# A change to a kernel

A Trainium2 kernel in Tile. Each change is traced through the code before it is run; then its result is given, and at the end why.

## The inputs

From the reference program:

~~~python
kernel_name = 'mk_gnn_ffn_d1_gnn_r8_0ffe34'
~~~

The reference program's inputs, by name, type and shape:

~~~text
x: float32 [6250, 256]
src: int32 [100000]
dst: int32 [100000]
L0_gnn_W: float32 [256, 256]
L0_gnn_att_src: float32 [8, 32]
L0_gnn_att_dst: float32 [8, 32]
L0_gnn_bias: float32 [256]
L0_gnn_ln_scale: float32 [256]
L0_gnn_ln_bias: float32 [256]
L0_ffn_W_gat: float32 [256, 16]
L0_ffn_att_src: float32 [4, 4]
L0_ffn_att_dst: float32 [4, 4]
L0_ffn_b_gat: float32 [16]
L0_ffn_ln_gamma: float32 [16]
L0_ffn_ln_beta: float32 [16]
L0_ffn_W1: float32 [4, 256, 512]
L0_ffn_b1: float32 [4, 512]
L0_ffn_W2: float32 [4, 512, 256]
L0_ffn_b2: float32 [4, 256]
L0_ffn_edge_index: int32 [2, 131072]
~~~

## The kernel

This version passes the check below. Parts that the changes do not touch are left out, as marked.

~~~python
import math
from contextlib import ExitStack
import concourse.bass as bass
import concourse.tile as tile
from concourse import mybir
from concourse._compat import with_exitstack
from concourse.masks import make_identity
F32 = mybir.dt.float32
F16 = mybir.dt.float16
BF = mybir.dt.bfloat16
I32 = mybir.dt.int32
I16 = mybir.dt.int16
AF = mybir.ActivationFunctionType
OP = mybir.AluOpType
AX = mybir.AxisListType
P = 128
N = 6250
NT = 49
D = 256
BIG = 1.0e30
OOB = 1048576.0
EPS = 1e-5
WS = 256.0
TB = 7
HOLD = 44
ZP = 3
KP = 35
KM = 2
KT = 1
BT = 3, 8, 12, 13, 13
NS = 20
YA = 4
XD = 0
XB = 7
YG = 5
SB = 3
NB = 4
NBB = 3
YBB = 5
LE = 3
SF = 16
LP = 6
LB = 0
PST = 1
GP = 7
ZLAG = 2
FAR = 64
S0 = 80
SG = 20
RG = 30
EG = 2, 0
EF = 1, 0
def raw(t, off, ap):
    return bass.AP(tensor=t.tensor, offset=t.offset + off, ap=ap)
def ioff(ap):
    return bass.IndirectOffsetOnAxis(ap=ap, axis=0)
class Phase:
    def __init__(self, name, nch, heads, ch, ends, cut=None, split=False):
# ... lines 59 to 67 left out
        self.split = split
        self.cut = nch if cut is None else cut
        self.groups, self.tiles = [], []
        for lo, hi in ((0, self.cut), (self.cut, nch)):
            c0 = lo
            while c0 < hi:
                n = self.g if hi - c0 > ends[0] * self.g else self.g // 2 if hi - c0 > ends[1] * self.g else self.g // 4
                n = min(n - c0 % n, hi - c0)
                self.groups.append((c0, n))
                c0 += n
            n = ((hi - lo - 1) % 127 + 32) // 32 * 32 - 1 if hi - lo > 127 else hi - lo
            while lo < hi:
                self.tiles.append((lo, min(n, hi - lo)))
                lo += n
                n = 127
        self.q7 = len(self.tiles)
        self.nm = sum(c0 < self.cut for c0, _ in self.tiles)
class K:
    def __init__(self, ctx, tc, a, out):
        self.ctx, self.tc, self.nc, self.a, self.out = ctx, tc, tc.nc, a, out
        self.const = ctx.enter_context(tc.tile_pool(name="const", bufs=1))
        self.dram = ctx.enter_context(tc.tile_pool(name="dram", bufs=1, space=bass.MemoryType.DRAM))
        self.misc = ctx.enter_context(tc.tile_pool(name="misc", bufs=3, space=bass.MemoryType.PSUM))
    def ps(self, name="m"):
        return self.misc.tile([P, 512], F32, tag="misc", name=name)
    def constants(self):
        nc, c = self.nc, self.const
        nc.scalar.preload_act_table_set("natural_log_exp_and_others")
        self.ident = c.tile([P, P], F32, name="ident")
        make_identity(nc, self.ident)
        self.iota = c.tile([P, P], F32, name="iota")
        nc.gpsimd.iota(self.iota, pattern=[[1, P]], base=0, channel_multiplier=0,
                       allow_small_or_imprecise_dtypes=True)
        self.iota_b = c.tile([P, P], BF, name="iota_b")
        nc.vector.tensor_copy(self.iota_b, self.iota)
        self.diff = diff = self.ec.tile([P, P], F32, name="diff")
        nc.gpsimd.iota(diff, pattern=[[1, P]], base=0, channel_multiplier=-1,
                       allow_small_or_imprecise_dtypes=True)
        self.sd = self.ec.tile([P, 2, P], BF, name="sd")
        self.su = self.ec.tile([P, 2, P], F32, name="su")
        for t, i, v in ((self.sd, 0, 1), (self.sd, 1, 1 - P), (self.su, 0, -1), (self.su, 1, P - 1)):
            nc.vector.tensor_scalar(t[:, i, :], diff, float(v), None, op0=OP.is_equal)
        self.node = c.tile([P, 2, NT], F32, name="node")
        nc.gpsimd.iota(self.node, pattern=[[FAR * P, 2], [P, NT]], base=0, channel_multiplier=1,
                       allow_small_or_imprecise_dtypes=True)
        self.iota16 = self.ec.tile([P, SB * P], I16, name="iota16")
        nc.gpsimd.iota(self.iota16, pattern=[[1, SB * P]], base=0, channel_multiplier=0)
        self.crow = self.ec.tile([8, P], F32, name="crows")
        nc.gpsimd.iota(self.crow, pattern=[[P, P]], base=-P, channel_multiplier=P * P,
                       allow_small_or_imprecise_dtypes=True)
        self.plus = c.tile([P, 1], F32, name="plus1")
        nc.vector.memset(self.plus, 1.0)
        self.none = c.tile([P, 1], F32, name="minus1")
        nc.vector.memset(self.none, -1.0)
    def expander(self, ph, tmp):
        nc = self.nc
        w = P * ph.h
        t = tmp.tile([P, P, ph.h], F32, tag="S0", name=f"expf{ph.n}")
        nc.gpsimd.iota(t, pattern=[[1, P], [0, ph.h]], base=0, channel_multiplier=-1,
                       allow_small_or_imprecise_dtypes=True)
        ph.exp = ph.pool.tile([P, w], BF, name=f"exp{ph.n}")
        nc.vector.tensor_scalar(ph.exp, t.rearrange("p a b -> p (a b)"), 0.0, None, op0=OP.is_equal)
    def structure(self, ph, dstf, srcf, tmp):
        nc, c, q = self.nc, self.const, ph.q
        n = ph.n
        if ph.split:
            ph.start = self.starts_matmul(ph, dstf, tmp)
        else:
            ph.start = self.starts_gather(ph, dstf, tmp)
        iota_q = self.iota[:, None, :].to_broadcast([P, q, P])
        iss = tmp.tile([P, q, P], F32, tag="S5", name=f"iss{n}")
        nc.vector.tensor_tensor(iss[:, :, 1:], dstf[:, :, 1:], dstf[:, :, : P - 1], op=OP.not_equal)
        nc.vector.memset(iss[:, :, 0:1], 1.0)
        ph.pen = ph.pool.tile([P, q, P + 1], BF, name=f"pen{n}")
# ... lines 142 to 144 left out
        seg = tmp.tile([P, q, P], F32, tag="S1", name=f"seg{n}")
        for i in range(q):
            nc.vector.tensor_tensor_scan(seg[:, i, :], iss[:, i, :], iss[:, i, :], 0.0, OP.max, OP.max)
        if ph.split:
            ph.segT = ph.pool.tile([P, q * P], BF, name=f"segT{n}")
        ph.srcT = ph.pool.tile([P, q * P], I32, name=f"srcT{n}")
        for src, dst in ((srcf, ph.srcT),) + (((seg, ph.segT),) if ph.split else ()):
            for i0 in range(0, q, 4):
                m = min(4, q - i0)
                pt = self.psr.tile([P, 512], F32, tag="srt", name="trn")
# ... lines 155 to 158 left out
        cols = tmp.tile([P, 3, q], F32, tag="cols", name=f"cols{n}")
# ... lines 160 to 162 left out
        ph.hidx = ph.pool.tile([P, q], I32, name=f"hidx{n}")
        nc.vector.tensor_scalar(ph.hidx, dstf[:, :, 0], float(N - 1), None, op0=OP.min)
        st, pn = ph.start(0)
        ph.ne = c.tile([P, NT], F32, name=f"ne{n}")
        nc.vector.tensor_tensor(ph.ne, pn[:, :NT], st[:, :NT], op=OP.is_gt)
        ph.aidx = c.tile([P, NT], I32, name=f"aidx{n}")
        nc.vector.tensor_tensor(ph.aidx, st[:, :NT], ph.ne, op=OP.mult)
        ph.used = c.tile([P, 1], I32, name=f"used{n}")
        nc.vector.tensor_copy(ph.used, st[:, NT - 1:NT])
        nc.vector.scalar_tensor_tensor(st[:, :NT], ph.ne, -OOB, st[:, :NT], op0=OP.mult, op1=OP.add)
        ph.zidx = ph.pool.tile([P, NT], I32, name=f"zidx{n}")
        nc.vector.tensor_scalar(ph.zidx, st[:, :NT], OOB, None, op0=OP.add)
        if ph.split:
            st, pn = ph.start(1)
            ph.mult = c.tile([P, NT], F32, name=f"mult{n}")
# ... lines 178 to 180 left out
    def squares(self, ph, tmp):
        nc, q, n = self.nc, ph.q, ph.n
        ph.SQ = self.dram.tile([5, q * P * P], BF, name=f"SQ{n}")
        def parts(x, hi, lo, m, tag):
            i = tmp.tile(m, I32, tag=tag[0], name="sqi")
            j = tmp.tile(m, I32, tag=tag[1], name="sqj")
            nc.vector.tensor_tensor(i, x, x, op=OP.mult)
            nc.vector.tensor_single_scalar(j, i, P - 1, op=OP.bitwise_and)
            nc.scalar.copy(lo, j)
            nc.vector.tensor_single_scalar(i, i, 16383 - (P - 1), op=OP.bitwise_and)
            nc.scalar.copy(hi, i)
        rq = [tmp.tile([P, q, P], BF, tag=t, name=f"rq{n}") for t in ("S0", "S2", "S5", "efsrc")]
# ... lines 193 to 197 left out
        row = tmp.tile([1, 5, P], BF, tag="cnt", name=f"sqr{n}")
# ... lines 199 to 201 left out
        rd = self.dram.tile([5, P], BF, name=f"sqd{n}")
        nc.sync.dma_start(rd.rearrange("(o s) e -> o s e", o=1), row)
        ph.sqr = ph.pool.tile([5, P], BF, name=f"sqc{n}")
        nc.sync.dma_start(ph.sqr, rd)
    def starts_matmul(self, ph, dstf, tmp):
        nc, q, n = self.nc, ph.q, ph.n
        hl = tmp.tile([P, q, 2, P], BF, tag="S2", name=f"hl{n}")
        di = tmp.tile([P, q, P], I32, tag="S3", name=f"di{n}")
        d2 = tmp.tile([P, q, P], I32, tag="S4", name=f"dj{n}")
# ... lines 211 to 215 left out
        rd = tmp.tile([P, q, 2, P + 1], BF, tag="S0", name=f"rd{n}")
        nc.vector.memset(rd[:, :, 0, 0:1], 1.0)
        nc.vector.memset(rd[:, :, 1, 0:1], 0.0)
        for i in range(q):
            pr = self.psr.tile([P, 512], F32, tag="srt", name="prev")
# ... lines 221 to 228 left out
    def starts_gather(self, ph, dstf, tmp):
        nc, q, n = self.nc, ph.q, ph.n
        rows = self.dram.tile([q * P, P], F32, name=f"dst{n}")
        nc.sync.dma_start(rows.rearrange("(q p) e -> p q e", p=P), dstf)
        hi = tmp.tile([P, 2, q], I32, tag="c7", name=f"hi{n}")
        hb = tmp.tile([P, 2, q], BF, name=f"hb{n}")
# ... lines 235 to 238 left out
        ol = tmp.tile([P, q, P], BF, tag="S2", name=f"ol{n}")
        oh = tmp.tile([P, q, NT], BF, tag="S4", name=f"oh{n}")
# ... lines 241 to 243 left out
        ph_ = self.pst.tile([P, 512], F32, tag="pst", name="hist")
        for i in range(q):
            nc.tensor.matmul(ph_[:, :NT], lhsT=ol[:, i, :], rhs=oh[:, i, :], start=(i == 0), stop=(i == q - 1))
        hs = tmp.tile([P, 2, NT], F32, tag="none", name=f"hs{n}")
        nc.vector.tensor_copy(hs[:, 0, :], ph_[:, :NT])
        up = tmp.tile([P, 2, P], F32, tag="S0", name=f"up{n}")
        nc.vector.memset(up[:, 0, :], 1.0)
        nc.vector.tensor_scalar(up[:, 1, :], self.diff, 0.0, None, op0=OP.is_gt)
        pc = self.pst.tile([P, 512], F32, tag="pst", name="smaller")
        for j in range(2):
            nc.tensor.matmul(pc[:, j * NT:(j + 1) * NT], lhsT=up[:, j, :], rhs=hs[:, 0, :], start=True, stop=True)
        ct = tmp.tile([P, 2, NT], F32, tag="less", name=f"ct{n}")
# ... lines 256 to 260 left out
        ci = tmp.tile([P, NT], I32, tag="zh", name=f"ci{n}")
        nc.vector.tensor_copy(ci, ct[:, 1, :])
        st = tmp.tile([P, NT + 1], F32, tag="st", name=f"st{n}")
        nc.vector.memset(st[:, NT:], 0.0)
        cnt = tmp.tile([P, NT], F32, tag="cnt", name=f"cnt{n}")
        for k in range(NT):
            r = tmp.tile([P, P], F32, tag="ind", name="crows", bufs=16)
# ... lines 268 to 273 left out
    def successors(self, st):
        nc = self.nc
        pn = self.psr.tile([P, 512], F32, tag="srt", name="next")
        nc.tensor.matmul(pn[:, :NT], lhsT=self.su[:, 0, :], rhs=st[:, :NT], start=True, stop=False)
        nc.tensor.matmul(pn[:, :NT], lhsT=self.su[:, 1, :], rhs=st[:, 1:], start=False, stop=True)
        return pn
    def starts(self, ph, half, rd, dstf, tmp):
        nc, q, n = self.nc, ph.q, f"{ph.n}{half}"
        st = tmp.tile([P, NT + 1], F32, tag="st", name=f"st{n}")
        nc.vector.memset(st[:, NT:], 0.0)
        cnt = tmp.tile([P, NT], F32, tag="cnt", name=f"cnt{n}")
        for k0 in range(0, NT, SB):
            m = min(SB, NT - k0)
            ind = [tmp.tile([P, SB * P], BF, tag="ind", name=f"ind{n}", bufs=16) for _ in range(q)]
# ... lines 288 to 290 left out
            pr = (self.psr.tile([P, 512], F32, tag="srt", name="rows") if k0 // SB % 2 else
                  self.pst.tile([P, 512], F32, tag="pst", name="rows"))
# ... lines 293 to 298 left out
            for j in range(m):
                less = tmp.tile([P, P], F32, tag="less", name="less")
# ... lines 301 to 307 left out
    def chains(self, ph, cols, tmp):
        nc, c, q, n = self.nc, self.const, ph.q, ph.n
        L = q * P
        W = L + 4
        hd = self.dram.tile([3, W], F32, name=f"hd{n}")
        for i in range(3):
            nc.sync.dma_start(raw(hd, i * W + 2, [[1, P], [P, q]]), cols[:, i, :])
        padding = tmp.tile([1, 3, 2], F32, tag="padding", name=f"padding{n}")
# ... lines 316 to 319 left out
        h3 = tmp.tile([q, 3, P], F32, tag="S2", name=f"h3{n}")
        l3 = tmp.tile([q, 3, P], F32, tag="S3", name=f"l3{n}")
        sl = tmp.tile([q, 2, P], F32, tag="S4", name=f"sl{n}")
# ... lines 323 to 334 left out
        crow = tmp.tile([q, P], F32, tag="S5", name=f"crow{n}")
# ... lines 336 to 340 left out
        sd = self.dram.tile([q, 2, P], F32, name=f"sd{n}")
        nc.sync.dma_start(sd, sl)
        srow = [tmp.tile([1, L], F32, tag=f"S{i}", name=f"srow{i}{n}") for i in range(2)]
# ... lines 344 to 347 left out
        LP = ph.tiles[-1][0] + P + 1
        WP = max(LP, L) + 1
        hvd = self.dram.tile([3, WP], F32, name=f"hvd{n}")
# ... lines 351 to 353 left out
        none = tmp.tile([1, 3, WP - L], F32, tag="none", name=f"none{n}")
# ... lines 355 to 359 left out
        c7 = tmp.tile([P, 3, ph.q7], F32, tag="c7", name=f"c7{n}")
        hrow = tmp.tile([P, ph.q7, P], F32, tag="S0", name=f"hrow{n}")
        runs = []
        for i, (c0, _) in enumerate(ph.tiles):
            if runs and c0 == ph.tiles[i - 1][0] + 127:
                runs[-1][1] += 1
            else:
                runs.append([i, 1])
        for lo, m in runs:
            o = ph.tiles[lo][0]
# ... lines 370 to 382 left out
        ph.gidx = ph.pool.tile([P, ph.q7], I32, name=f"gidx{n}")
        ph.sidx = ph.pool.tile([P, ph.q7], I32, name=f"sidx{n}")
        nc.vector.tensor_copy(ph.gidx, c7[:, 1, :])
        nc.vector.tensor_copy(ph.sidx, c7[:, 2, :])
        hvr = tmp.tile([P, ph.q7], F32, tag="hvr", name=f"hvr{n}")
        nc.vector.scalar_tensor_tensor(hvr, c7[:, 0, :], 0.0, c7[:, 0, :], op0=OP.is_ge, op1=OP.add)
        nc.vector.tensor_scalar(hvr, hvr, 1.0, None, op0=OP.subtract)
        ph.L = ph.pool.tile([P, ph.q7, P], F32, name=f"L{n}")
        nc.vector.tensor_tensor(ph.L, hrow, hvr[:, :, None].to_broadcast([P, ph.q7, P]), op=OP.is_equal)
        ph.pc = ph.pool.tile([ph.h, ph.q7, P + 1], BF, name=f"pc{n}")
# ... lines 393 to 398 left out
    def zinit(self, ph, tmp):
        nc = self.nc
        rows = ph.nch * P
        ph.Z = self.dram.tile([rows, ph.h], F32, name=f"Z{ph.n}")
        ph.Zh = self.dram.tile([ph.q * P, ph.h], F32, name=f"Zh{ph.n}")
        ph.P = self.dram.tile([rows, ph.w2], F32, name=f"P{ph.n}")
        tot = rows * ph.h // P
        big = tmp.tile([P, 512], F32, tag="S4", name="bigneg")
# ... lines 407 to 411 left out
    def pinit(self, ph, tmp, anchors):
        nc = self.nc
        zc = tmp.tile([P, 512], F32, name="zeros")
        nc.vector.memset(zc, 0.0)
        tot = (ph.nch - ph.cut) * ph.w2
        zp = ph.P[ph.cut * P:, :].rearrange("(p a) w -> p (a w)", p=P)
        for i, o in enumerate(range(0, tot, 512)):
            m = min(512, tot - o)
            with self.tc.issue_after(anchors[i % len(anchors)][1]):
                nc.scalar.dma_start(zp[:, o:o + m], zc[:, :m])
    def zfill(self, ph, adst, ks, before):
        nc = self.nc
        for k in ks:
            s = nc.gpsimd.indirect_dma_start(
                out=ph.Z[:, :], out_offset=ioff(ph.zidx[:, k:k + 1]), in_=adst[:, k, :],
                in_offset=None, bounds_check=ph.nch * P - 1, oob_is_err=False)
            for o in before:
                self.tc.declare_no_dep(s.ins, o.ins, reason="rows of other nodes")
            before.append(s)
    def zheads(self, ph, adtab, tmp):
        nc = self.nc
        zh = tmp.tile([P, ph.q, ph.h], F32, tag="zh", name=f"zh{ph.n}")
        for i in range(ph.q):
            nc.gpsimd.indirect_dma_start(
                out=zh[:, i, :], out_offset=None, in_=adtab[:, :], in_offset=ioff(ph.hidx[:, i:i + 1]),
                bounds_check=N - 1, oob_is_err=False)
        nc.sync.dma_start(ph.Zh.rearrange("(q p) h -> p q h", p=P), zh)
    def group(self, ph, gi, table, gp, wp):
        nc, H, C, F = self.nc, ph.h, ph.c, ph.f
        c0, n = ph.groups[gi]
        R = n * H
        qi, cc = c0 // P, c0 % P
        hg = ph.g // 2
        ga = [gp.tile([P, hg, ph.w2], F32, tag="ga", name="ga") for _ in range(0, n, hg)]
        parts = [(x, i * hg, min(n - i * hg, hg)) for i, x in enumerate(ga)]
        for i in range(n):
            pool = nc.gpsimd.indirect_dma_start(
                out=ga[i // hg][:, i % hg, :ph.w1], out_offset=None, in_=table[:, :],
                in_offset=ioff(ph.srcT[:, c0 + i:c0 + i + 1]), bounds_check=N - 1, oob_is_err=False)
        zl = wp.tile([P, ph.g, H], F32, tag="zl", name="zl")
        nc.sync.dma_start(zl[1:, :n, :], ph.Z.rearrange("(c e) h -> e c h", e=P)[1:, c0:c0 + n, :])
        nc.sync.dma_start(zl[0:1, :n, :], ph.Zh.rearrange("(o c) h -> o c h", o=1)[:, c0:c0 + n, :])
        asr = wp.tile([P, ph.g, H], F32, tag="asr", name="asr")
# ... lines 455 to 457 left out
        if not ph.split:
            sq = wp.tile([5, ph.g * P], BF, tag="sq", name="sq")
# ... lines 460 to 466 left out
        pe = wp.tile([P, P + 1], F32, tag="pe", name="pe")
        act = nc.scalar.copy(pe[:R], pen)
        t = wp.tile([P, 4, P], F32, tag="t", name="t")
# ... lines 470 to 477 left out
        wm = wp.tile([P, 2, P], F32, tag="wm", name="wm")
# ... lines 479 to 487 left out
    def group_sums(self, ph, state, wp, rp, sub, per_bank, banks=(), first=None):
        nc, H, C, F = self.nc, ph.h, ph.c, ph.f
        c0, n, ga, sq = state
        for s0 in range(0, n, sub):
# ... lines 492 to 497 left out
            if ph.split:
                gb = wp.tile([P, 3, sub, ph.w2], BF, tag="gb", name="gb", bufs=32 // sub)
# ... lines 500 to 504 left out
            M = wp.tile([P, sub, P], BF if ph.split else F32, tag="M", name="M", bufs=32 // sub if ph.split else 2)
# ... lines 506 to 509 left out
            else:
                pd = self.md.tile([P, sub, P], F32, tag="md", name="md")
# ... lines 512 to 515 left out
            ob = wp.tile([P, sub, ph.w2], F32, tag="ob", name="ob", bufs=32 // sub if ph.split else 2)
            for b0 in range(0, m, per_bank):
                mb = min(per_bank, m - b0)
                turn = b0 // per_bank % (2 + len(banks))
                if turn < 2:
                    po = rp.tile([P, 512], F32, tag="po", name="po")
                else:
                    po = banks[turn - 2][0].tile([P, 512], F32, tag=banks[turn - 2][1], name="po")
# ... lines 524 to 532 left out
    def carry_rows(self, ph, q, prev, cp, end=None):
# ... lines 534 to 536 left out
        r0 = cp.tile([P, ph.w2], F32, tag="r0", name="r0")
# ... lines 538 to 545 left out
    def carry(self, ph, q, r0, cp):
# ... lines 547 to 549 left out
        m0 = cp.tile([H, 3, P], F32, tag="m0", name="m0")
# ... lines 551 to 558 left out
        sc = cp.tile([P, 2, H], F32, tag="sc", name="sc")
# ... lines 560 to 563 left out
        g = cp.tile([P, ph.w2], F32, tag="g", name="g")
# ... lines 565 to 567 left out
    def carry_gather(self, ph, q, cp):
        nc = self.nc
        rows = sum(ph.tiles[q]) * P
        ag = cp.tile([P, ph.w2], F32, tag="ag", name="ag")
        nc.gpsimd.indirect_dma_start(
            out=ag, out_offset=None, in_=ph.P[:rows, :], in_offset=ioff(ph.gidx[:, q:q + 1]),
            bounds_check=rows - 1, oob_is_err=False)
        return ag
    def carry_add(self, ph, g, ag, cp):
        nc, H = self.nc, ph.h
        e = cp.tile([P, 3, H], F32, tag="e", name="e")
        nc.vector.tensor_tensor(e[:, 0, :], ag[:, ph.w1:], g[:, ph.w1:], op=OP.max)
        nc.vector.tensor_tensor(e[:, 1, :], ag[:, ph.w1:], e[:, 0, :], op=OP.subtract)
        nc.vector.tensor_tensor(e[:, 2, :], g[:, ph.w1:], e[:, 0, :], op=OP.subtract)
        nc.scalar.activation(e[:, 1:, :], e[:, 1:, :], AF.Exp)
        gs = cp.tile([P, ph.w2], F32, tag="gs", name="gs")
        self.scale_rows(ph, ag, e[:, 1, :])
        self.scale_rows(ph, g, e[:, 2, :], gs)
        nc.vector.tensor_tensor(ag[:, :ph.w1], ag[:, :ph.w1], gs[:, :ph.w1], op=OP.add)
        nc.vector.tensor_copy(ag[:, ph.w1:], e[:, 0, :])
    def carry_put(self, ph, q, ag):
        rows = sum(ph.tiles[q]) * P
        self.nc.gpsimd.indirect_dma_start(
            out=ph.P[:rows, :], out_offset=ioff(ph.sidx[:, q:q + 1]), in_=ag, in_offset=None,
            bounds_check=rows - 1, oob_is_err=False)
    def after(self, instructions):
        st = ExitStack()
        for i in instructions:
            st.enter_context(self.tc.issue_after(i))
        return st
# ... lines 598 to 607 left out
            def rest():
                with self.tc.If(ph.reach > ph.cut * P):
                    list(self.some(ph, table, gp, wp, rp, cp, sub, per_bank,
                                   range(ng, len(ph.groups)), range(nm, ph.q7), []))
# ... lines 612 to 647 left out
    def scale_rows(self, ph, x, s, out=None):
        nc, H, C, F = self.nc, ph.h, ph.c, ph.f
        out = x if out is None else out
        nc.vector.tensor_tensor(out[:, :F].rearrange("p (h c) -> p h c", h=H),
                                x[:, :F].rearrange("p (h c) -> p h c", h=H),
                                s[:, :, None].to_broadcast([P, H, C]), op=OP.mult)
        nc.vector.tensor_tensor(out[:, F:ph.w1], x[:, F:ph.w1], s, op=OP.mult)
    def rstd(self, out, var, tmp, tag, scale=1.0):
        nc = self.nc
        n = var.shape[-1]
        v = tmp.tile([P, 3, n], F32, tag=f"rs{tag}{n}", name="rs", bufs=2)
        x, y, t = (v[:, i, :n] for i in range(3))
        nc.vector.tensor_scalar(x, var, scale, EPS, op0=OP.mult, op1=OP.add)
        nc.scalar.activation(t, x, AF.Ln)
        nc.scalar.activation(y, t, AF.Exp, scale=-0.5)
        nc.vector.tensor_tensor(t, y, y, op=OP.mult)
        nc.vector.scalar_tensor_tensor(t, t, -0.5, x, op0=OP.mult, op1=OP.mult)
        nc.vector.scalar_tensor_tensor(out, t, 1.5, y, op0=OP.add, op1=OP.mult)
    def load_rows(self, eng, tile_, src, k0, m, cols):
        full = m if (k0 + m) * P <= N else m - 1
        if full:
            eng.dma_start(tile_[:, :full, :], src[k0 * P:(k0 + full) * P, :].rearrange("(k p) d -> p k d", p=P))
        if full < m:
            r = N - (k0 + full) * P
            eng.dma_start(tile_[:r, full, :], src[(k0 + full) * P:N, :])
    def store_rows(self, dst, tile_, k0, m, eng=None):
        eng = eng or self.nc.sync
        full = m if (k0 + m) * P <= N else m - 1
        if full:
            eng.dma_start(dst[k0 * P:(k0 + full) * P, :].rearrange("(k p) d -> p k d", p=P), tile_[:, :full, :])
        if full < m:
            r = N - (k0 + full) * P
            eng.dma_start(dst[(k0 + full) * P:N, :], tile_[:r, full, :])
    def phase0(self, ph, p0, rp):
        nc, a, c = self.nc, self.a, self.const
        H = 8
        wc = self.ec.tile([P, 2, D + 2 * H], F32, name="wc")
        nc.scalar.dma_start(wc[:, :, :D], a["L0_gnn_W"].rearrange("(k p) d -> p k d", p=P))
        att = p0.tile([P, 2, D], F32, name="att")
        for i, nm in enumerate(("L0_gnn_att_src", "L0_gnn_att_dst")):
            nc.scalar.dma_start(att[:, i, :], raw(a[nm], 0, [[0, P], [1, D]]))
        wa = p0.tile([P, 2, D], F32, name="wa")
# ... lines 690 to 693 left out
        self.T1 = self.dram.tile([N, D + H], F32, name="T1")
        self.AD1 = self.dram.tile([N, H], F32, name="AD1")
        self.ad1 = self.ec.tile([P, NT, H], F32, name="ad1")
        self.mv = self.ec.tile([P, NT, 2], F32, name="mv")
        self.rs = self.ec.tile([P, NT], F32, name="rs0")
        self.nmr = self.ec.tile([P, NT], F32, name="nmr")
        self.XN = self.dram.tile([NT * P, D], F32, name="XN")
# ... lines 701 to 703 left out
    def phase0_rows(self, b, p0, rp, wc):
        nc, a, H = self.nc, self.a, 8
        k0 = b * TB
        x = p0.tile([P, TB, D], F32, tag="x", name="x", bufs=2)
# ... lines 708 to 710 left out
        st = p0.tile([P, TB, 6], F32, tag="st6", name="st6", bufs=2)
# ... lines 712 to 718 left out
        for i0 in range(0, TB, 2):
            m = min(2, TB - i0)
            pt = self.ps("xT")
            xn = p0.tile([P, 2, D], F32, tag="xn", name="xn", bufs=3)
# ... lines 723 to 731 left out
            xT = p0.tile([P, 4, P], F32, tag="xnT", name="xnT", bufs=3)
            nc.scalar.copy(xT[:, :2 * m].rearrange("p a b -> p (a b)"), pt[:, :2 * m * P])
            for i in range(m):
                k = k0 + i0 + i
                po = rp.tile([P, 512], F32, tag="po", name="po")
# ... lines 737 to 739 left out
                t = p0.tile([P, D + 2 * H], F32, tag="t1", name="t1", bufs=4)
# ... lines 741 to 744 left out
    def bcast(self, name, m, pool=None):
        t = (pool or self.const).tile([P, m], F32, name=f"bc_{name}")
        self.nc.scalar.dma_start(t, raw(self.a[name], 0, [[0, P], [1, m]]))
        return t
    def residuals(self, p, anchors):
        nc, a = self.nc, self.a
        lb = self.bcast("L0_gnn_ln_bias", D, self.ec)
        g = p.tile([1, D], F32, tag="rx", name="gbias")
        gs = p.tile([1, 3, D], BF, tag="ro", name="gparts")
# ... lines 754 to 759 left out
        self.GB = self.dram.tile([3, D], BF, name="GB")
        nc.scalar.dma_start(self.GB.rearrange("(o s) d -> o s d", o=1), gs)
        self.XB = self.dram.tile([NT * P, D], F32, name="XB")
        for k in range(0, NT, 2):
            m = min(2, NT - k)
            with self.tc.issue_after(anchors[2 + k * RG // NT][0]):
                x = p.tile([P, 2, D], F32, tag="rx" if k % 4 else "ro", name="rx")
# ... lines 767 to 769 left out
                nc.vector.tensor_tensor(x[:, :m], x[:, :m], lb[:, None, :].to_broadcast([P, m, D]), op=OP.add)
                nc.sync.dma_start(self.XB[k * P:(k + m) * P, :].rearrange("(k p) d -> p k d", p=P), x[:, :m])
    def gnn_edges(self, ph, tmp):
        nc, a = self.nc, self.a
        out = []
        E = a["dst"].shape[0]
        full = E // P
        fq = full // P
        for nm, pad in (("dst", 8191), ("src", 0)):
            ti = tmp.tile([P, ph.q, P], I32, tag="S3" if nm == "dst" else "S1", name=f"ei{nm}")
# ... lines 780 to 787 left out
            tf = tmp.tile([P, ph.q, P], F32, tag=f"ef{nm}", name=f"ef{nm}")
            if nm == "src":
                nc.vector.tensor_scalar(tf, ti, float(N - 1), None, op0=OP.min)
            else:
                nc.vector.tensor_scalar(tf, ti, 8191.0, None, op0=OP.min)
            out.append(tf)
        return out
    def sort_edges(self, ph, tmp, sp, out, anchors):
        nc, a = self.nc, self.a
        ei = a["L0_ffn_edge_index"]
        T = 1024
        pi = sp.tile([P, 1], I32, name="pi")
        nc.gpsimd.iota(pi, pattern=[[0, 1]], base=0, channel_multiplier=1)
        bit = sp.tile([P, 8], I32, name="bit")
# ... lines 802 to 805 left out
        sgn = sp.tile([P, 9], F32, name="sgn")
        nc.vector.tensor_scalar(sgn[:, :8], bit, -2.0, 1.0, op0=OP.mult, op1=OP.add)
        chg = sp.tile([P, 8], F32, name="chg")
        nc.vector.tensor_copy(chg[:, 0:1], sgn[:, 0:1])
        nc.vector.tensor_tensor(chg[:, 1:8], sgn[:, 1:8], sgn[:, 0:7], op=OP.mult)
        def buf(nm):
            return sp.tile([P, T], F32, tag="key", name=nm, bufs=2)
        steps = [0]
        def step(x, j, flip=False):
            steps[0] += 1
            if steps[0] <= S0:
                with self.tc.issue_after(self.early):
                    return step_(x, j, flip)
            with self.tc.issue_after(anchors[1 + (steps[0] - S0) * SG // (153 - S0)][0]):
                return step_(x, j, flip)
        def step_(x, j, flip):
            y = buf("y")
            xv = x.rearrange("p (n w d) -> p n w d", w=2, d=j)
            yv = y.rearrange("p (n w d) -> p n w d", w=2, d=j)
            lo, hi, oh = xv[:, :, 0, :], xv[:, :, 1, :], yv[:, :, 1, :]
            if flip:
                hi, oh = hi[:, :, ::-1], oh[:, :, ::-1]
            nc.vector.tensor_tensor(yv[:, :, 0, :], lo, hi, op=OP.min)
            nc.vector.tensor_tensor(oh, lo, hi, op=OP.max)
            return y
        x = buf("x0")
        e2 = ei.rearrange("s (p t) -> s p t", p=P)
        for t in range(0, T, 512):
            k = x[:, t:t + 512].bitcast(I32)
            si = sp.tile([P, 512], I32, tag="rx", name="si")
            di = sp.tile([P, 512], I32, tag="ro", name="dii")
# ... lines 837 to 854 left out
        for s in range(1, 8):
            y = buf("ys")
            nc.vector.tensor_scalar(y, x, chg[:, s:s + 1], None, op0=OP.mult)
            x = self.flip_pt(y, buf, sp)
# ... lines 859 to 867 left out
        kd = self.dram.tile([P, T], F32, name="keys")
        nc.sync.dma_start(kd, x)
        kt = tmp.tile([P, ph.q, P], F32, tag="S0", name="kt")
        nc.sync.dma_start(kt, kd.rearrange("a t -> (a t)").rearrange("(q p e) -> p q e", p=P, e=P))
        ki = kt.bitcast(I32)
        kj = tmp.tile([P, ph.q, P], I32, tag="S1", name="kj")
        nc.vector.tensor_single_scalar(kj, ki, 13, op=OP.logical_shift_right)
        nc.vector.tensor_single_scalar(kj, kj, 16383, op=OP.bitwise_and)
        tf = tmp.tile([P, ph.q, P], F32, tag="efdst", name="sdst")
        nc.vector.tensor_copy(tf, kj)
        out.append(tf)
        kj2 = tmp.tile([P, ph.q, P], I32, tag="S2", name="kj2")
        nc.vector.tensor_single_scalar(kj2, ki, 8191, op=OP.bitwise_and)
        tf = tmp.tile([P, ph.q, P], F32, tag="efsrc", name="ssrc")
        nc.vector.tensor_copy(tf, kj2)
        out.append(tf)
    def flip_pt(self, x, buf, sp):
        nc = self.nc
        y = buf("yt")
        for h in range(2):
            pt = self.psr.tile([P, 512], F32, tag="srt", name="srt")
            for b in range(4):
                o = (h * 4 + b) * P
                nc.tensor.transpose(pt[:, b * P:(b + 1) * P], x[:, o:o + P], self.ident)
            nc.scalar.copy(y[:, h * 512:(h + 1) * 512], pt)
        return y
    def weights(self, wp, anchors):
        nc, a, c = self.nc, self.a, self.const
        self.wd = self.dram.tile([8, P, 2, 1024], F16, name="wd")
        self.b1 = c.tile([P, 4, 4], F32, name="b1")
        nc.scalar.dma_start(self.b1, a["L0_ffn_b1"].rearrange("e (f p) -> p e f", p=P))
        for e in range(4):
            for i, src, w in ((e, a["L0_ffn_W1"][e].rearrange("(k p) f -> p k f", p=P), 512),
                              (e + 4, a["L0_ffn_W2"][e].rearrange("(f p) d -> p f d", p=P), 256)):
                for h in range(2):
                    with self.tc.issue_after(anchors[8 + 3 * i + h][1]):
                        s = wp.tile([P, 512], F32, tag="wst", name="wst")
                        m = 512 // w
                        nc.scalar.dma_start(s.rearrange("p (k f) -> p k f", f=w), src[:, h * m:(h + 1) * m])
                        hl = wp.tile([P, 2, 512], F16, tag="whl", name="whl")
                        self.split(hl[:, 0], hl[:, 1], s)
                        nc.sync.dma_start(self.wd[i][:, :, h * 512:(h + 1) * 512], hl)
        H = 4
        wg = self.wg = c.tile([P, 2, 24], F32, name="wg")
        nc.scalar.dma_start(wg[:, :, :16], a["L0_ffn_W_gat"].rearrange("(k p) d -> p k d", p=P))
        t = wp.tile([P, 2, 16], F32, name="wgt")
        at = wp.tile([P, 2, 16], F32, name="wga")
# ... lines 915 to 920 left out
    def split(self, hi, lo, x):
        nc = self.nc
        nc.scalar.mul(hi, x, WS)
        nc.vector.scalar_tensor_tensor(lo, x, WS, hi, op0=OP.mult, op1=OP.subtract)
    def nodes1(self, ph, nx, np_, rp, pf, tp):
        nc, c = self.nc, self.const
        sc = self.bcast("L0_gnn_ln_scale", D, np_)
        self.Y = self.dram.tile([5, NT * P, D], F32, name="Y")
        self.xf = [self.slot([P, 2, 4, P], F32, "xf") for _ in range(-(-NT // 4))]
        self.w1, self.w2 = [], []
        for e in range(4):
            self.w1.append(self.slot([P, 2, 2, 512], F16, "w1", e == 3))
            self.w2.append(self.slot([P, 2, 4, 256], F16, "w2", e == 3))
        self.T2 = self.dram.tile([N, 20], F32, name="T2")
        self.AD2 = self.dram.tile([N, 4], F32, name="AD2")
        self.t2 = c.tile([P, NT, 24], F32, name="t2")
        one = np_.tile([3, P], BF, name="one")
        nc.vector.memset(one, 1.0)
        gb = np_.tile([3, D], BF, name="gb")
        nc.scalar.dma_start(gb, self.GB)
        before, done = [], []
        for b, k0 in enumerate(range(0, NT, NB)):
            nb = min(NB, NT - k0)
            A = np_.tile([P, NB, ph.w1], F32, tag="A", name="A", bufs=NBB)[:, :nb, :]
            for i in range(nb):
                self.gather_a(ph, A[:, i, :], k0 + i)
            done.append(range(k0, k0 + nb))
            rc = np_.tile([P, NB, 8], F32, tag="rc", name="rc", bufs=4)[:, :nb]
            nc.vector.tensor_scalar(rc, A[:, :, D:D + 8], 1e-16, None, op0=OP.add)
            nc.vector.reciprocal(rc, rc)
            nc.vector.tensor_tensor(rc, rc, ph.ne[:, k0:k0 + nb, None].to_broadcast([P, nb, 8]), op=OP.mult)
            ys = np_.tile([P, NB, D], F32, tag="ys", name="ys", bufs=YBB)[:, :nb, :]
            sm = np_.tile([P, NB], F32, tag="s0", name="sums", bufs=4)[:, :nb]
            for i in range(nb):
                k = k0 + i
                xb = np_.tile([P, D], F32, tag="xb", name="xb", bufs=3)
                nc.sync.dma_start(xb, self.XN[k * P:(k + 1) * P, :])
                z = A[:, i, :D]
                eng = nc.gpsimd if k >= NB * NBB and k % ZP == 1 else nc.vector
                eng.tensor_tensor(z.rearrange("p (h c) -> p h c", h=8), z.rearrange("p (h c) -> p h c", h=8),
                                        rc[:, i, :, None].to_broadcast([P, 8, 32]), op=OP.mult)
                pz = (rp.tile([P, 512], F32, tag="po", name="pz") if i % 2 else
                      pf.tile([P, 512], F32, tag=("pm", "py")[i // 2 % 2], name="pz"))
# ... lines 964 to 966 left out
                q = np_.tile([P, D], F32, tag="q", name="q", bufs=3)
                nc.scalar.activation(q, pz[:, :D], AF.Exp, bias=self.none)
                nc.vector.scalar_tensor_tensor(ys[:, i, :], q, 1.0, pz[:, :D], op0=OP.min, op1=OP.max,
                                               accum_out=sm[:, i:i + 1])
            nm, var, scale = self.moments(ys, sm, np_)
            if k0 == HOLD // NB * NB:
                for w in self.w1 + self.w2:
                    nc.vector.tensor_copy(w[:, 0, 0, 0:1], ys[:, 0, 0:1])
            rs = np_.tile([P, NB], F32, tag="nrs", name="nrs", bufs=4)[:, :nb]
            self.rstd(rs, var, np_, "1", scale)
            for i in range(nb):
                k = k0 + i
                y = ys[:, i, :]
                xb = np_.tile([P, D], F32, tag="xb2", name="xb2", bufs=4)
                nc.sync.dma_start(xb, self.XB[k * P:(k + 1) * P, :])
                nc.vector.scalar_tensor_tensor(y, y, nm[:, i:i + 1], sc, op0=OP.add, op1=OP.mult)
                nc.vector.scalar_tensor_tensor(y, y, rs[:, i:i + 1], xb, op0=OP.mult, op1=OP.add)
                nc.sync.dma_start(self.Y[4, k * P:(k + 1) * P, :], y)
            mean, var, _ = self.moments(ys, None, np_)
            rs2 = np_.tile([P, 2, NB], F32, tag="nrs2", name="nrs2", bufs=4)[:, :, :nb]
            self.rstd(rs2[:, 0], var, np_, "2")
            nc.vector.scalar_tensor_tensor(rs2[:, 1], mean, -1.0, rs2[:, 0], op0=OP.mult, op1=OP.mult)
            for i in range(nb):
                k = k0 + i
                xn = np_.tile([P, D], F32, tag="xn2", name="xn2", bufs=3)
                if k % 4 < XD:
                    nc.vector.tensor_scalar(xn, ys[:, i, :], rs2[:, 0, i:i + 1], rs2[:, 1, i:i + 1],
                                            op0=OP.mult, op1=OP.add)
                else:
                    nc.scalar.activation(xn, ys[:, i, :], AF.Identity, bias=rs2[:, 1, i:i + 1],
                                         scale=rs2[:, 0, i:i + 1])
                pt = self.ps("x2T")
# ... lines 999 to 1002 left out
                if i == 0:
                    pg = tp.tile([P, NB, 24], F32, tag="tp", name="t2p")
# ... lines 1005 to 1011 left out
    def moments(self, x, sums, np_):
        nc, m = self.nc, x.shape[1]
        if sums is not None:
            w = np_.tile([P, 2, NB], F32, tag="mw", name="mw", bufs=4)[:, :, :m]
            nc.vector.tensor_scalar(w[:, 0], sums, -1.0 / D, None, op0=OP.mult)
            for i in range(m):
                j = np_.tile([P, D], F32, tag="sq", name="sq", bufs=1)
                nc.scalar.activation(j, x[:, i, :], AF.Square, bias=w[:, 0, i:i + 1], accum_out=w[:, 1, i:i + 1])
            return w[:, 0], w[:, 1], 1.0 / D
        mv = np_.tile([P, NB, 2], F32, tag="mv", name="mv", bufs=8)[:, :m]
        st = np_.tile([P, NB, 6], F32, tag="st6", name="nst", bufs=8)[:, :m]
# ... lines 1023 to 1026 left out
    def slot(self, shape, dtype, name, last=False):
        return self.lx.tile(shape, dtype, tag="last" if last else "slot", name=name, bufs=2 if last else NS)
    def gather_a(self, ph, A, k):
        return self.nc.gpsimd.indirect_dma_start(
            out=A, out_offset=None, in_=ph.P[:, :], in_offset=ioff(ph.aidx[:, k:k + 1]),
            bounds_check=ph.nch * P - 1, oob_is_err=False)
    def experts(self, fp, pf):
        nc = self.nc
        for e in range(4):
            for w, i in ((self.w1[e], e), (self.w2[e], e + 4)):
                nc.scalar.dma_start(w.rearrange("p s k f -> p s (k f)"), self.wd[i])
        b2 = fp.tile([P, 4, D], F32, name="b2")
        nc.scalar.dma_start(b2, raw(self.a["L0_ffn_b2"], 0, [[0, P], [D, 4], [1, D]]))
        self.xs = []
        for e in range(4):
            for b in range(-(-NT // 4)):
                nt = min(4, NT - b * 4)
                if e == 0:
                    x = self.slot([P, 2, 2, 512], F16, "xs")
                    xv = x.rearrange("p s j (k t) -> p s j k t", t=P)
                    nc.scalar.copy(xv[:, 0, :, :nt], self.xf[b][:, :, :nt])
                    nc.vector.tensor_tensor(xv[:, 1, :, :nt], self.xf[b][:, :, :nt], xv[:, 0, :, :nt], op=OP.subtract)
                    self.xs.append(x)
                T = nt * P
                t0 = b * 512
                hh = fp.tile([P, 4, 512], F16, tag="hh", name="hh", bufs=2)
                hl = fp.tile([P, 4, 512], F16, tag="hl", name="hl", bufs=2)
                for f in range(4):
                    pm = pf.tile([P, 512], F32, tag="pm", name="pm")
                    n = 0
                    for ww, xx in ((0, 0), (1, 0), (0, 1)):
                        for j in range(2):
                            nc.tensor.matmul(pm[:, :T], lhsT=self.w1[e][:, ww, j, f * P:(f + 1) * P],
                                             rhs=self.xs[b][:, xx, j, :T], start=(n == 0), stop=(n == 5))
                            n += 1
                    ge = fp.tile([P, 512], F32, tag="ge", name="ge", bufs=3)
                    gelu = nc.scalar.activation(ge[:, :T], pm[:, :T], AF.Gelu, bias=self.b1[:, e, f:f + 1],
                                                scale=1.0 / WS)
                    nc.vector.tensor_copy(hh[:, f, :T], ge[:, :T])
                    nc.vector.tensor_tensor(hl[:, f, :T], ge[:, :T], hh[:, f, :T], op=OP.subtract)
                self.gelu = gelu.ins
                yb = fp.tile([P, 4, D], F32, tag="yb", name="yb", bufs=2)
                for t in range(0, nt, 2):
                    m = min(2, nt - t)
                    py = pf.tile([P, 512], F32, tag="py", name="py")
                    for u in range(m):
                        n = 0
                        for f in range(4):
                            for xx, ww in ((hh, 0), (hh, 1), (hl, 0)):
                                nc.tensor.matmul(py[:, u * D:(u + 1) * D], lhsT=xx[:, f, (t + u) * P:(t + u + 1) * P],
                                                 rhs=self.w2[e][:, ww, f, :], start=(n == 0), stop=(n == 11))
                                n += 1
                    nc.vector.scalar_tensor_tensor(
                        yb[:, t:t + m, :], py[:, :m * D].rearrange("p (a d) -> p a d", a=m), 1.0 / WS,
                        b2[:, e:e + 1, :].to_broadcast([P, m, D]), op0=OP.mult, op1=OP.add)
                nc.sync.dma_start(self.Y[e, t0:t0 + T, :].rearrange("(k p) d -> p k d", p=P), yb[:, :nt, :])
    def loops(self, ph, np_):
        nc = self.nc
        V = nc.vector
        far = np_.tile([P, 20], F32, name="far")
# ... lines 1087 to 1089 left out
        e = np_.tile([P, 2, NT, 4], F32, name="le")
        q = np_.tile([P, NT, 4], F32, name="lq")
# ... lines 1092 to 1101 left out
        w = np_.tile([P, NT // 2 + 1, 16], F32, name="lw")
# ... lines 1103 to 1109 left out
    def nodes2_begin(self, ffn, np_, anchors):
        nc, a = self.nc, self.a
        bg = self.bcast("L0_ffn_b_gat", 16)
        lg = self.bcast("L0_ffn_ln_gamma", 16)
        lb = self.bcast("L0_ffn_ln_beta", 16)
        ear = np_.tile([P, 4, 4], F32, name="ear")
        nc.gpsimd.iota(ear, pattern=[[1, 4], [-1, 4]], base=0, channel_multiplier=0,
                       allow_small_or_imprecise_dtypes=True)
        nc.vector.tensor_scalar(ear, ear, 0.5, None, op0=OP.is_gt)
        V = nc.vector
        lh = np_.tile([P, 4], F32, name="lh")
        V.tensor_reduce(lh, lb.rearrange("p (h e) -> p e h", h=4), axis=AX.X, op=OP.add)
        top = np_.tile([P, NT], F32, name="top")
        V.tensor_scalar(top, ffn.ne, 0.5, 2.0 * BIG, op0=OP.subtract, op1=OP.mult)
        self.g2 = bg, lg, lh, ear, top
        self.ys = [self.load_y(k) for k in range(NS + 2 + YA)]
    def load_y(self, k):
        i = k % (NS + 2 + YA)
        if i < YA:
            y = self.ya.tile([P, 4, D], F32, tag="y", name="ya", bufs=YA)
        else:
            y = self.slot([P, 4, D], F32, "y", i >= NS + YA)
        self.nc.sync.dma_start(y, self.Y[:4, k * P:(k + 1) * P, :].rearrange("e p d -> p e d"))
        return y
    def nodes2(self, ph, np_, anchors):
        nc = self.nc
        with self.after((self.gelu, anchors[-1][1])):
            nc.scalar.preload_act_table_set("natural_log_exp_and_others")
        As, batches = [], []
        for nb in BT:
            batches.append((sum(m for _, m in batches), nb))
        for k0, nb in batches:
            A = np_.tile([P, nb, ph.w2], F32, name=f"A2{k0}")
            for i in range(nb):
                nc.gpsimd.indirect_dma_start(
                    out=A[:, i, :], out_offset=None, in_=ph.P[:, :], in_offset=ioff(ph.aidx[:, k0 + i:k0 + i + 1]),
                    bounds_check=ph.nch * P - 1, oob_is_err=False)
            As.append(A)
        gates = []
        for i, (k0, nb) in enumerate(batches):
            gates.append(self.gates(k0, nb, As[i], ph, np_))
            if i:
                self.combine(*batches[i - 1], gates[i - 1], np_)
        self.combine(*batches[-1], gates[-1], np_)
    def gates(self, k0, nb, A, ph, np_):
        nc = self.nc
        V = nc.vector
        bg, lg, lb, ear, top = self.g2
        def tl(shape, nm, bufs=1):
            n = math.prod(shape)
            t = np_.tile([P, n // nb * max(BT)], F32, tag=nm, name=nm, bufs=bufs)[:, :n]
            names = "abc"[:len(shape)]
            return t.rearrange(f"p ({' '.join(names)}) -> p {' '.join(names)}", **dict(zip(names, shape)))
# ... lines 1163 to 1170 left out
        M = tl([nb, 4], "gM")
        V.tensor_tensor(M, m, s, op=OP.max)
# ... lines 1173 to 1222 left out
    def combine(self, k0, nb, gw, np_):
        nc = self.nc
        V = nc.vector
        for i in range(nb):
            k = k0 + i
            r = min(P, N - k * P)
            x1 = np_.tile([P, D], F32, tag="x1", name="x1", bufs=XB)
            nc.sync.dma_start(x1, self.Y[4, k * P:(k + 1) * P, :])
            y = self.ys[k]
            late = k >= KP
            three = not late and k % KM < KT
            n = 3 if three else 2
            dg = np_.tile([P, 3, P], F32, tag="dg", name="dg", bufs=3)
            pb = self.ps("gb2")[:, :D]
            if not late:
                nc.tensor.matmul(pb, lhsT=self.ident, rhs=x1, start=True, stop=False)
            for u in range(n):
                nc.scalar.mul(dg[:, u, :], self.ident, gw[:, i, 1 + u:2 + u])
                nc.tensor.matmul(pb, lhsT=dg[:, u, :], rhs=y[:, 1 + u, :], start=(u == 0 and late), stop=(u == n - 1))
            o = np_.tile([P, D], F32, tag="o", name="o", bufs=3)
            V.scalar_tensor_tensor(o, y[:, 0, :], gw[:, i, 0:1], pb, op0=OP.mult, op1=OP.add)
            if late:
                nc.scalar.mul(y[:, 3, :], y[:, 3, :], gw[:, i, 3:4])
                nc.gpsimd.tensor_tensor(x1, x1, y[:, 3, :], op=OP.add)
                V.tensor_tensor(o, o, x1, op=OP.add)
            elif not three:
                V.scalar_tensor_tensor(o, y[:, 3, :], gw[:, i, 3:4], o, op0=OP.mult, op1=OP.add)
            nc.sync.dma_start(self.out[k * P:k * P + r, :], o[:r])
            if k + NS + 2 + YA < NT:
                self.ys.append(self.load_y(k + NS + 2 + YA))
@with_exitstack
def kernel_body(ctx, tc, args, out):
    nc = tc.nc
    k = K(ctx, tc, args, out)
    gnn = Phase("g", -(-args["dst"].shape[0] // P), 8, 32, EG)
    ffn = Phase("f", args["L0_ffn_edge_index"].shape[1] // P, 4, 4, EF, cut=603, split=True)
    early = ExitStack()
    k.ec = early.enter_context(tc.tile_pool(name="ec", bufs=1))
    gnn.pool, ffn.pool = k.ec, k.const
    k.constants()
    tmp = early.enter_context(tc.tile_pool(name="tmp", bufs=1))
    k.pst = early.enter_context(tc.tile_pool(name="pst", bufs=PST, space=bass.MemoryType.PSUM))
    k.md = early.enter_context(tc.tile_pool(name="md", bufs=1, space=bass.MemoryType.PSUM))
    k.psr = early.enter_context(tc.tile_pool(name="psr", bufs=1, space=bass.MemoryType.PSUM))
    k.rp = rp = early.enter_context(tc.tile_pool(name="rp", bufs=2, space=bass.MemoryType.PSUM))
    dstf, srcf = k.gnn_edges(gnn, tmp)
    cols = k.structure(gnn, dstf, srcf, tmp)
    with tc.tile_pool(name="p0", bufs=1) as p0:
# ... lines 1271 to 1279 left out
    gp = early.enter_context(tc.tile_pool(name="gp", bufs=GP))
    wp = early.enter_context(tc.tile_pool(name="wp", bufs=2))
    cp = early.enter_context(tc.tile_pool(name="cp", bufs=1))
    sp = early.enter_context(tc.tile_pool(name="sp", bufs=1))
# ... lines 1284 to 1293 left out
    tmp2 = ctx.enter_context(tc.tile_pool(name="tmp2", bufs=1))
    gp2 = ctx.enter_context(tc.tile_pool(name="gp2", bufs=6))
    wp2 = ctx.enter_context(tc.tile_pool(name="wp2", bufs=2))
    rp2 = ctx.enter_context(tc.tile_pool(name="rp2", bufs=2, space=bass.MemoryType.PSUM))
    pf = ctx.enter_context(tc.tile_pool(name="pf", bufs=1, space=bass.MemoryType.PSUM))
    cp2 = ctx.enter_context(tc.tile_pool(name="cp2", bufs=2))
    k.lx = ctx.enter_context(tc.tile_pool(name="lx", bufs=1))
    if True:
        with tc.tile_pool(name="n1", bufs=1) as n1, \
                tc.tile_pool(name="tp", bufs=1, space=bass.MemoryType.PSUM) as tp:
# ... lines 1304 to 1308 left out
        k.lag = 1
        anchors = k.edges(ffn, k.T2, gp2, wp2, rp2, cp2, SF, SF)
        k.pinit(ffn, tmp2, anchors)
        with k.after(anchors[LP]):
            k.loops(ffn, tmp2)
        k.ya = ctx.enter_context(tc.tile_pool(name="ya", bufs=1))
        with tc.tile_pool(name="fp", bufs=1) as fp:
            k.experts(fp, pf)
    n2 = ctx.enter_context(tc.tile_pool(name="n2", bufs=1))
    k.nodes2_begin(ffn, n2, anchors)
    k.rest()
    k.nodes2(ffn, n2, anchors)
_INS = ['x', 'src', 'dst', 'L0_gnn_W', 'L0_gnn_att_src', 'L0_gnn_att_dst', 'L0_gnn_bias', 'L0_gnn_ln_scale',
        'L0_gnn_ln_bias', 'L0_ffn_W_gat', 'L0_ffn_att_src', 'L0_ffn_att_dst', 'L0_ffn_b_gat', 'L0_ffn_ln_gamma',
        'L0_ffn_ln_beta', 'L0_ffn_W1', 'L0_ffn_b1', 'L0_ffn_W2', 'L0_ffn_b2', 'L0_ffn_edge_index']
_OUTS = [((6250, 256), 'float32')]
def kernel(**inputs):
# ... lines 1326 to 1332 left out
    for name in _INS:
        a = _np.ascontiguousarray(inputs[name])
        arrays[f"in_{name}_dram"] = a
        args[name] = nc.dram_tensor(f"in_{name}_dram", a.shape, _mybir.dt.from_np(a.dtype), kind="ExternalInput").ap()
    outs = []
    for i, (shape, dtype) in enumerate(_OUTS):
        dt = _mybir.dt.from_np(_np.dtype(dtype))
        outs.append(nc.dram_tensor(f"out_{i}_dram", shape, dt, kind="ExternalOutput").ap())
# ... lines 1341 to 1345 left out
~~~

## The check

Each version is built for the chip and then run in the instruction-level simulator with its race detector on. The run must end, and the outputs must be finite and agree with the reference within bounds. A version can fail by a data race, a semaphore race, a deadlock, NaN or inf, wrong values, a read of memory that it has not written, or a refusal by the build. The simulator fills memory that was never written with NaN and refuses most reads of bytes that still belong to an earlier tile. Tile gives a tile its slot at its first write; tiles of one tag take their slots in the order in which the code first writes them, while other ready work may be reordered; a deadlock over slots is found when the kernel is built. The race detector takes semaphore waits and drains, with what follows from them, as order. Queue order serves between TensorE's matmuls and transposes, except in the row-tile case below; on another engine it does not order a compute instruction's write after an earlier compute instruction's read, whatever the distance. It also counts as data races, when nothing orders them, two engines on one PSUM bank and 32-partition quadrant, reads included; two matmuls from different row tiles of one tiling mode into one bank and quadrant; and two Pool instructions in which different Q7 cores both read or both write the same 16 partitions, the cores being counted from each operand's start partition. A wait on an engine's compute instruction covers its earlier compute instructions. Most reads of SBUF or PSUM bytes last written under another tensor's name are refused, padding included.

## Change 1, to the kernel above

~~~diff
--- before.py
+++ after.py
@@ -24,14 +24,14 @@
 TB = 7
 HOLD = 44
 ZP = 3
-KP = 35
+KP = 30
 KM = 2
 KT = 1
-BT = 3, 8, 12, 13, 13
+BT = 3,8,12,13,13
 NS = 20
 YA = 4
+YX = 4
 XD = 0
-XB = 7
 YG = 5
 SB = 3
 NB = 4
@@ -1122,13 +1122,14 @@
         top = np_.tile([P, NT], F32, name="top")
         V.tensor_scalar(top, ffn.ne, 0.5, 2.0 * BIG, op0=OP.subtract, op1=OP.mult)
         self.g2 = bg, lg, lh, ear, top
-        self.ys = [self.load_y(k) for k in range(NS + 2 + YA)]
+        self.ys = [self.load_y(k) for k in range(self.ny)]
     def load_y(self, k):
-        i = k % (NS + 2 + YA)
-        if i < YA:
-            y = self.ya.tile([P, 4, D], F32, tag="y", name="ya", bufs=YA)
-        else:
-            y = self.slot([P, 4, D], F32, "y", i >= NS + YA)
+        i = k % self.ny
+        for n, pool, tag in self.yslots:
+            if i < n:
+                break
+            i -= n
+        y = pool.tile([P, 4, D], F32, tag=tag, name="y", bufs=n)
         self.nc.sync.dma_start(y, self.Y[:4, k * P:(k + 1) * P, :].rearrange("e p d -> p e d"))
         return y
     def nodes2(self, ph, np_, anchors):
@@ -1226,7 +1227,7 @@
         for i in range(nb):
             k = k0 + i
             r = min(P, N - k * P)
-            x1 = np_.tile([P, D], F32, tag="x1", name="x1", bufs=XB)
+            x1 = self.xp.tile([P, D], F32, tag="ga", name="x1")
             nc.sync.dma_start(x1, self.Y[4, k * P:(k + 1) * P, :])
             y = self.ys[k]
             late = k >= KP
@@ -1248,8 +1249,8 @@
             elif not three:
                 V.scalar_tensor_tensor(o, y[:, 3, :], gw[:, i, 3:4], o, op0=OP.mult, op1=OP.add)
             nc.sync.dma_start(self.out[k * P:k * P + r, :], o[:r])
-            if k + NS + 2 + YA < NT:
-                self.ys.append(self.load_y(k + NS + 2 + YA))
+            if k + self.ny < NT:
+                self.ys.append(self.load_y(k + self.ny))
 @with_exitstack
 def kernel_body(ctx, tc, args, out):
     nc = tc.nc
@@ -1315,6 +1316,10 @@
         with tc.tile_pool(name="fp", bufs=1) as fp:
             k.experts(fp, pf)
     n2 = ctx.enter_context(tc.tile_pool(name="n2", bufs=1))
+    yx = ctx.enter_context(tc.tile_pool(name="yx", bufs=1))
+    k.yslots = (YA, k.ya, "y"), (NS, k.lx, "slot"), (2, k.lx, "last"), (2, wp2, "M"), (YX, yx, "y")
+    k.ny = sum(n for n, _, _ in k.yslots)
+    k.xp = gp2
     k.nodes2_begin(ffn, n2, anchors)
     k.rest()
     k.nodes2(ffn, n2, anchors)
~~~

### Trace

**1. The diff, hunk by hunk.**
- Constants: `KP` goes 35 to 30 (which rows k take the `late` path in `combine`), `BT` only loses spaces, `YX = 4` is new, `XB = 7` goes.
- `nodes2_begin`: the list of prefetched y tiles becomes `range(self.ny)` instead of `range(NS + 2 + YA)`, which was 26.
- `load_y`: the slot is picked by walking `self.yslots`; pool, tag and bufs come from there.
- `combine`: x1 moves from `np_` tag "x1" (7 buffers) to `self.xp` tag "ga", and the reload distance becomes `self.ny`.
- `kernel_body`: a new pool `yx`; `k.yslots` names `k.ya` "y" (4), `k.lx` "slot" (20), `k.lx` "last" (2), `wp2` "M" (2), `yx` "y" (4); `k.xp = gp2`.

**2. Names and the walk in `load_y`.** `k.ny` = 4 + 20 + 2 + 2 + 4 = 32. k = 0 to 3 give `ya`; k = 4 has i = 4, becomes 0 and takes "slot"; k = 23 is the last of "slot"; 24 and 25 take "last"; 26 and 27 take `wp2` "M"; 28 to 31 take `yx`. k = 32 wraps to `ya`, k = 48 has i = 16 and takes "slot". `yslots`, `ny` and `xp` are all set before `k.nodes2_begin`. Reloads: `combine` at k = 0 appends ys[32], and k = 16 appends ys[48], the last of 49. ys[k] therefore exists before each use. No trouble here.

**3. Shapes in the borrowed tags.** y is [P, 4, 256] F32, 4096 bytes per partition. M in `group_sums` is `[P, sub, P]` in BF when `ph.split`; `k.edges(ffn, ..., SF, SF)` passes sub = 16, so 16 × 128 × 2 = 4096 bytes, and `bufs=32 // sub` = 2. The sizes and the count agree with `(2, wp2, "M")`. x1 needs 1024 bytes; ga is `[P, hg, ph.w2]` F32, whose g and w2 are set on unprinted lines. A tag's slot takes the largest tile anyway.

**4. `KP = 30`.** For k = 30 to 34 the row goes `late`: n = 2, the first matmul has `start=(u == 0 and late)`, true at u = 0, and stop comes at u = 1. y[:, 3] is scaled on ScalarE, added into x1 on GpSimd (both SBUF), then o + x1 on VectorE. All four experts and x1 are counted once. For k = 29, `three` is false (29 % 2 = 1), x1 enters through `ident`, and y[:, 3] is added by `scalar_tensor_tensor`. Both sums are complete, and the operands are legal.

**5. x1 in gp2 "ga".** The pool has 6 buffers. Can x1 block a gather? The ga tiles are requested by `group`, in `edges` and in `rest`, both ahead of `k.nodes2` in the code. x1 is first written in `combine`, after them all, so x1 waits for ga readers and never the reverse. Among themselves, the x1 tiles of trip k and k + 6 are ordered by the release of the earlier one: its matmul, or the add into o. That closes it.

**6. Y tiles in wp2 "M".** Who else takes this tag, and when? `nodes2_begin` is called before `k.rest()`. It runs `self.load_y(k) for k in range(self.ny)`, so y26 and y27 are written first, by `nc.sync.dma_start(y, ...)`, into both "M" slots. Next, `k.rest()` runs `list(self.some(ph, table, gp, wp, rp, cp, sub, per_bank, range(ng, len(ph.groups)), ...))` under `tc.If`. The printed parameters are those of `edges`, called with `gp2, wp2`. The body of `some` is not printed, but the groups it takes go through `group` and `group_sums`, the only printed routines for groups, and `group_sums` asks for `wp.tile([P, sub, P], ..., tag="M", ...)` at every sub-step.

**7. Are there groups in `rest`?** `Phase` builds groups for (0, cut) and (cut, nch) with cut = 603, and `pinit` fills `(ph.nch - ph.cut) * ph.w2` columns of the part past the cut. `sort_edges` works on 128 × 1024 keys, consistent with nch well above 603. So the body of the If has groups; it is traced and scheduled whatever the runtime value of `ph.reach`.

**8. When do y26 and y27 release their slots?** Their readers are `y = self.ys[k]` in `combine` at k = 26 and 27. The batches start at 0, 3, 11, 23, 36; rows 26 and 27 lie in the batch (23, 12). That `combine` needs `gates[3]`, which uses `As[3]`, gathered by `indirect_dma_start(... in_=ph.P[:, :], in_offset=ioff(ph.aidx...))` after `rest`. `rest` writes rows of `ph.P`: its `carry_put` writes `out=ph.P[:rows, :]`, and its groups' sums belong to the chunks past the cut. The gather may read any row of P, so it follows those writes.

**9. The cycle.** The first M tile of `rest` needs a slot of "M". Both are held by y26 and y27, written earlier under the same tag. They are freed only after `combine(26)` and `combine(27)`. Those wait for gates, which wait for the gather of P, which waits for `rest`, which waits for its M tile. Could the scheduler write the M tiles of `rest` first? Tiles of one tag are first written in code order, and the code has the y loads first. Could y26 be loaded late? That does not help either: the M tiles of `rest` come behind it in the tag's order. No reordering opens the ring.

**10. The other y pools.** `ya`, "slot", "last" and `yx` have no requester inside `rest`; "slot" held xf, weights and xs, all read in `experts` or before, in code ahead of the loads. Only "M" is used again by `rest`.

**11. Space.** `yx` adds 4 × 4096 = 16 KiB while x1 gives back 7 KiB, a growth of 9 KiB. `fp` is closed by then, but the tiles of n2, tmp2 and wp2 are partly unprinted, so no total can be formed.

**12. Weighing.** The cycle of step 9 holds on every schedule and is found when slots are allocated at build. A space refusal is only possible, with no printed total to support it. The other changes trace clean. The forecast is a deadlock over the "M" slots of `wp2`.

Verdict before the run: it deadlocks (chance of passing: 6 in 100).

### Result

The version deadlocked.

~~~text
DeadlockException: Deadlock detected!
Tile M_26036 (needed by I-25863, BassTileConditionalBlock from kernel.py::609) is waiting for a slot of tag 'M' (without tag= or offset=, a tile's tag is its name) of pool 'wp2' (bufs=2); all of that tag's slots are held by y_25851, y_25853.
Tile y_29592 (needed by I-29593, InstDMACopy from kernel.py::1133) is waiting for a slot of tag 'y' (without tag= or offset=, a tile's tag is its name) of pool 'ya' (bufs=4); all of that tag's slots are held by y_25799, y_25801, y_25803, y_25805.
Tile y_29711 (needed by I-29712, InstDMACopy from kernel.py::1133) is waiting for a slot of tag 'slot' of pool 'lx' (bufs=20); all of that tag's slots are held by y_25807, y_25809, y_25811, y_25813, y_25815, y_25817, y_25819, y_25821, y_25823, y_25825, y_25827, y_25829, y_25831, y_25833, y_25835, y_25837, y_25839, y_25841, y_25843, y_25845.
If the tiles on a line above must be live at the same time, raise bufs= for their tag or give some of them another tag.
  line 1346, in kernel: with _tile.TileContext(nc, schedule_with_timeline_sim=True) as tc:
~~~

## Trying a fix

Steps 6 to 9 found this fault: `M_26036`, needed by the block `I-25863` of `rest`, waits for tag "M" of `wp2`, held by `y_25851` and `y_25853`, the loads 26 and 27. The "ya" and "slot" lines are reloads waiting behind it. The two loads must follow `rest`.

~~~diff
--- before.py
+++ after.py
@@ -1123,5 +1123,5 @@
         V.tensor_scalar(top, ffn.ne, 0.5, 2.0 * BIG, op0=OP.subtract, op1=OP.mult)
         self.g2 = bg, lg, lh, ear, top
-        self.ys = [self.load_y(k) for k in range(self.ny)]
+        self.ys = [self.load_y(k) for k in range(self.ny - self.yslots[-1][0])]
     def load_y(self, k):
         i = k % self.ny
@@ -1137,4 +1137,5 @@
         with self.after((self.gelu, anchors[-1][1])):
             nc.scalar.preload_act_table_set("natural_log_exp_and_others")
+        self.ys += [self.load_y(k) for k in range(len(self.ys), self.ny)]
         As, batches = [], []
         for nb in BT:
@@ -1318,5 +1319,5 @@
     n2 = ctx.enter_context(tc.tile_pool(name="n2", bufs=1))
     yx = ctx.enter_context(tc.tile_pool(name="yx", bufs=1))
-    k.yslots = (YA, k.ya, "y"), (NS, k.lx, "slot"), (2, k.lx, "last"), (2, wp2, "M"), (YX, yx, "y")
+    k.yslots = (YA, k.ya, "y"), (NS, k.lx, "slot"), (2, k.lx, "last"), (YX, yx, "y"), (2, wp2, "M")
     k.ny = sum(n for n, _, _ in k.yslots)
     k.xp = gp2
~~~

`nodes2_begin` now loads y0 to y29 into pools that `rest` does not use. `nodes2` adds y30 and y31 in the "M" slots after `rest` in the code, so they wait for its M tiles and never the reverse. Reloads start at y32, and none returns to "M". Slot counts and sizes are unchanged. The remaining risk is a fault that the deadlock hid, such as a race or a wrong value in the borrowed "ga" tiles; that weighs little. Chance of passing: 87 in 100.

The patched version passed the check.

The run confirms that with the "M" loads behind `rest` the build finds an order and the outputs agree; the patched version was not run on a chip. The patch cures the fault. It gives up the early start of two of the 32 loads, y30 and y31, which no longer overlap `rest`. The reordering of `k.yslots` was not tested alone. That `rest` takes no slot of the tags that y0 to y29 hold rests in part on the left-out body of `some`; the build, which found no deadlock, bears it out.

## Why change 1 failed

The rule that decides is Tile's: tiles of one tag take their slots in the order in which the code first writes them, so when all slots of the tag are held, a later tile waits for an earlier holder to be released, even when that holder's last reader depends on the later tile. Before the change no y tile used `wp2`: `load_y` took only `k.ya` and `k.lx`, which `rest` does not request.

On a chip. The build stops while the instructions are being ordered, so no program exists and nothing reaches a chip.

The trace in hindsight. The forecast was right, by the right cause: steps 6 and 9 decided it. Step 8 has one wrong number, "the batch (23, 12)". With `BT` 3, 8, 12, 13, 13 that batch is (23, 13); rows 26 and 27 still lie in it.

Steps 6 to 8 rested in part on the left-out body of `some`. The message confirms that the conditional block needs an M tile; the chain through `ph.P` is not named there. The space total that step 11 left open is settled by the patched version, which keeps `yx` and its four tiles and was built.

To carry over. When prefetched tiles borrow another phase's pool tag, check whether any code between the prefetch and its last reader requests that tag again, and whether that reader depends on that code. If both hold and the borrowed tiles leave that code too few free slots, the build deadlocks. Place the prefetch after the last such request, borrow fewer slots, or give the tiles slots of their own.
